# A change to a kernel

A Trainium2 kernel in raw Bass for eight cores. Each change is traced through the code before it is run; then its result is given, and at the end why.

## The inputs

From the reference program:

~~~python
kernel_name = 'mk_adaln_ffn_d1_seqx_r8_1b8680'
~~~

The reference program's inputs, by name, type and shape, before any split over the cores:

~~~text
x: float32 [128, 32, 512]
itok_B_0_23: int32 [128]
L0_cond_W: float32 [512, 512]
L0_cond_b: float32 [512]
L0_cond_lora_As: float32 [32, 512, 16]
L0_cond_lora_Bs: float32 [32, 16, 512]
L0_ffn_qweight_gu: uint32 [64, 2752]
L0_ffn_qzeros_gu: uint32 [4, 344]
L0_ffn_scales_gu: float32 [4, 2752]
L0_ffn_g_idx_gu: int32 [512]
L0_ffn_qweight_down: uint32 [172, 512]
L0_ffn_qzeros_down: uint32 [10, 64]
L0_ffn_scales_down: float32 [10, 512]
L0_ffn_g_idx_down: int32 [1376]
~~~

## The kernel

This version passes the check below. Parts that the changes do not touch are left out, as marked.

~~~python
from contextlib import ExitStack
import concourse.bass as bass
import numpy as np
from concourse import mybir
F32 = mybir.dt.float32
F32R = mybir.dt.float32r
I32 = mybir.dt.int32
U32 = mybir.dt.uint32
U16 = mybir.dt.uint16
U8 = mybir.dt.uint8
ALU = mybir.AluOpType
ACT = mybir.ActivationFunctionType
AX_X = mybir.AxisListType.X
CORES = 8
P = 128
D = 512
KT = D // P
F = 1376
FT = -(-F // P)
BATCHES, T = 128, 32
TOKENS = BATCHES * T // CORES
CORE_BATCHES = BATCHES // CORES
SLOTS, R = 32, 16
LB = P // R
LG = CORE_BATCHES // LB
LN = LB * T
LORA_SCALE = 2.0
NIBBLES = 8
BYTES = NIBBLES // 2
TILE_WORDS = P // NIBBLES
GU_GROUPS = D // P
D_GROUPS = F // P
GU_WORDS = F // NIBBLES
D_WORDS = D // NIBBLES
GU_BYTES = 2 * KT * F
Z_WORDS = 2 * GU_GROUPS * TILE_WORDS
LOW_NIBBLES = 0x0F0F0F0F
ALL_BITS = 0xFFFFFFFF
BIAS = -16.0
EARLY, PREPARED = 3, 2
ZEROS_OF = [range(0, 3), range(3, 7), range(7, 11)]
DOWN_ZEROS_OF = [range(0, 4), range(4, 10)]
GU_SLOTS, D_SLOTS, SUM_SLOTS, H_SLOTS = 6, 6, 3, 4
N_GROUPS = KT + FT
I_GROUP = 0
I_COUNT = I_GROUP + N_GROUPS
I_LAST = I_COUNT + N_GROUPS
I_EXPECT = I_LAST + N_GROUPS
I_SHIFT = I_EXPECT + N_GROUPS
INTS = I_SHIFT + 2
C_ONES = 0
C_BIAS = C_ONES + 2
C_GU = C_BIAS + KT
N_GU = FT * 2 * GU_GROUPS
C_D = C_GU + N_GU
N_D = KT * D_GROUPS
C_MASK = C_D + N_D
COLUMNS = C_MASK + LB
R_GU = FT * 2 * (GU_GROUPS - 1)
R_D = KT * (D_GROUPS - 1)
RATIOS = R_GU + R_D
RATIO_MAX = 4096.0
def width(m):
    return min(P, F - m * P)
FIRST_HALF, SECOND_HALF = (0, 3), (1, 2)
OUT_ORDER = FIRST_HALF + SECOND_HALF
LAST_BANK = OUT_ORDER[-1]
SCALAR_ONLY = (1, 2)
def group_of(m):
    return min(m, D_GROUPS - 1)
def adaln_ffn(nc, xT, adapter_ints, ints, wcT, columns, lora_a, lora_b, q_gu, z_gu, z_gu_rows, q_d, q_d_tail, z_d, z_d_rows,
              identity,
              s_gu_rows, s_d_rows, outT):
    with ExitStack() as ctx:
        def sb(name, shape, dt=F32):
            return ctx.enter_context(nc.sbuf_tensor(name, shape, dt))
        def sem(name):
            return ctx.enter_context(nc.semaphore(name))
        x_in = sb("x_in", [P, KT, TOKENS])
        x_hi = sb("x_hi", [P, KT, TOKENS], F32R)
        x_lo = sb("x_lo", [P, KT, TOKENS], F32R)
        wc_in = sb("wc_in", [P, KT, D])
        wc_hi = sb("wc_hi", [P, KT, D], F32R)
        wc_lo = sb("wc_lo", [P, KT, D], F32R)
        y_hi = sb("y_hi", [P, KT, TOKENS], F32R)
        y_lo = sb("y_lo", [P, KT, TOKENS], F32R)
        a_rows = sb("a_rows", [P, LG, D])
        a_sb = sb("a_sb", [P, LG, KT * P])
        b_in = sb("b_in", [P, LG, D])
        ranks = sb("ranks", [P, TOKENS])
        q_gu_sb = sb("q_gu_sb", [P, GU_BYTES // 4], U32)
        q_d_sb = sb("q_d_sb", [P, FT, D // 4], U32)
        zw_gu = sb("zw_gu", [P, 2 * GU_GROUPS * GU_WORDS], U32)
        zw_d = sb("zw_d", [P, FT, D_WORDS], U32)
        z_gu_sb = sb("z_gu_sb", [P, 2 * GU_GROUPS * F // 4], U32)
        z_d_sb = sb("z_d_sb", [P, FT, D // 4], U32)
        gu_sum = sb("gu_sum", [P, SUM_SLOTS, 2 * KT * P // 2], U16)
        d_sum = sb("d_sum", [P, SUM_SLOTS, D // 2], U16)
        gu_w = sb("gu_w", [P, GU_SLOTS, 2 * KT * P], F32R)
        d_w = sb("d_w", [P, D_SLOTS, D], F32R)
        gate = sb("gate", [P, 2, TOKENS])
        h_in = sb("h_in", [P, 2, TOKENS])
        columns_sb = sb("columns_sb", [P, COLUMNS])
        inverse = sb("inverse", [P, N_GU + N_D])
# ... lines 105 to 110 left out
        ident = sb("ident", [P, P])
        slot = sb("slot", [P, LG])
        slot_wrap = sb("slot_wrap", [P, LG])
        rows = sb("rows", [P, LG], U32)
# ... lines 115 to 120 left out
        warm = sb("warm", [P, 1])
        h_hi, h_lo = x_hi, x_lo
        rank_mask = columns_sb[:, C_MASK:]
        zw_by_group = zw_gu[:].rearrange("p (g w) -> p g w", g=GU_GROUPS)
# ... lines 125 to 127 left out
        s_gu = columns_sb[:, C_GU:C_D].rearrange("p (m h g) -> p m h g", h=2, g=GU_GROUPS)
        s_d = columns_sb[:, C_D:C_MASK].rearrange("p (j g) -> p j g", g=D_GROUPS)
        r_gu = ratios[:, 0:R_GU].rearrange("p (m h g) -> p m h g", h=2, g=GU_GROUPS - 1)
        r_d = ratios[:, R_GU:].rearrange("p (j g) -> p j g", g=D_GROUPS - 1)
        shift_main = ints_sb[:, I_SHIFT:I_SHIFT + 1].bitcast(U32)
        shift_tail = ints_sb[:, I_SHIFT + 1:I_SHIFT + 2].bitcast(U32)
# ... lines 134 to 136 left out
        psum = ctx.enter_context(nc.psum_tensor("psum", [P, 2 * KT, TOKENS], F32))
        gu_ps, down_ps = psum[:, 0:KT, :], psum[:, KT:, :]
        adapter_ints_loaded, ints_loaded = sem("adapter_ints_loaded"), sem("ints_loaded")
        columns_loaded, ident_loaded = sem("columns_loaded"), sem("ident_loaded")
        x_loaded = [sem(f"x_loaded{k}") for k in range(KT)]
        wc_loaded = [sem(f"wc_loaded{k}") for k in range(KT)]
        a_loaded = [sem(f"a_loaded{g}") for g in range(LG)]
        b_loaded = sem("b_loaded")
        z_gu_loaded = [sem(f"z_gu_loaded{i}") for i in range(3)]
        z_d_loaded = [sem(f"z_d_loaded{i}") for i in range(2)]
        q_gu_loaded = [sem(f"q_gu_loaded{i}") for i in range(3)]
        q_d_loaded = [sem(f"q_d_loaded{i}") for i in range(3)]
        warm_step, dve_step = sem("warm_step"), sem("dve_step")
        rows_made, odd_made, odd_filled, odd_taken = (sem("rows_made"), sem("odd_made"), sem("odd_filled"),
                                                      sem("odd_taken"))
        inverse_made, ratios_made, squares_made = sem("inverse_made"), sem("ratios_made"), sem("squares_made")
        x_hi_made, x_lo_made, wc_hi_made = sem("x_hi_made"), sem("x_lo_made"), sem("wc_hi_made")
        wc_lo_made = sem("wc_lo_made")
        a_turned, a_made = sem("a_turned"), sem("a_made")
        ranks_filled, ranks_made = sem("ranks_filled"), sem("ranks_made")
        cond_filled, y_hi_made, y_lo_made = sem("cond_filled"), sem("y_hi_made"), sem("y_lo_made")
        gu_summed, gu_made = sem("gu_summed"), sem("gu_made")
        d_summed, d_made = sem("d_summed"), sem("d_made")
        gu_filled = [sem(f"gu_filled{b}") for b in range(KT)]
        gu_passed = [sem(f"gu_passed{b}") for b in range(KT)]
        down_filled = [sem(f"down_filled{j}") for j in range(KT)]
        down_passed = [sem(f"down_passed{j}") for j in range(KT)]
        h_hi_made, h_lo_made = sem("h_hi_made"), sem("h_lo_made")
        last_h_hi_made, last_h_lo_made = sem("last_h_hi_made"), sem("last_h_lo_made")
        out_made, out_stored = sem("out_made"), sem("out_stored")
        group_rows_made, zeros_gathered = sem("group_rows_made"), sem("zeros_gathered")
        scale_rows_made, scales_gathered = sem("scale_rows_made"), sem("scales_gathered")
        w_scaled, w_hi_made, w_lo_made = sem("w_scaled"), sem("w_hi_made"), sem("w_lo_made")
        general_filled, general_gated, general_h_made = (sem("general_filled"), sem("general_gated"),
                                                         sem("general_h_made"))
        dw_scaled, dw_hi_made, dw_lo_made = sem("dw_scaled"), sem("dw_hi_made"), sem("dw_lo_made")
        general_done = sem("general_done")
        def in_both_forms(engine, run):
            engine.wait_ge(odd_taken, 1)
            odd_count = engine.value_load(odd_rows_i[0:1, 0:1], min_val=0, max_val=P * (N_GROUPS + RATIOS))
            with engine.If(odd_count < 1):
                run(True)
            with engine.Else():
                run(False)
        def gu_bank(m, half):
            return m % 2 * 2 + half
        def gu_turn(m, g):
            return m // 2 * GU_GROUPS + g
        def gu_words(m):
            return slice(m * 2 * KT * P // 4, (m * P + width(m)) * 2 * KT // 4)
        def q_of(m, dt):
            return q_gu_sb[:, gu_words(m)].bitcast(dt).rearrange("p (g n) -> p g n", g=GU_GROUPS)
        def zeros_words(tiles):
            return slice(tiles.start * Z_WORDS, min(tiles.stop * Z_WORDS, 2 * GU_GROUPS * GU_WORDS))
        def z_of(m, dt):
            words = slice(m * 2 * Z_WORDS, m * 2 * Z_WORDS + KT * width(m) // 2)
            return z_gu_sb[:, words].bitcast(dt).rearrange("p (g n) -> p g n", g=GU_GROUPS)
        def general_z_of(m, dt):
            words = slice(m * 2 * P // 4, (m * P + width(m)) * 2 // 4)
            return z_by_group[:, :, words].bitcast(dt)
        block = ctx.enter_context(nc.Block())
        @block.sync
        def _(sp):
            def load_q_gu(i, tiles):
                words = slice(gu_words(tiles.start).start, gu_words(tiles.stop - 1).stop)
                for part in range(2):
                    sp.dma_start(q_gu_sb[part * P // 2:(part + 1) * P // 2, words], q_gu[:, words]
                                 ).then_inc(q_gu_loaded[i], 16)
            def load_z_gu(i):
                words = zeros_words(ZEROS_OF[i])
                sp.dma_start(zw_gu[:, words], z_gu[:, words]).then_inc(z_gu_loaded[i], 16)
            def load_z_d(i):
                tiles = DOWN_ZEROS_OF[i]
                words = slice(tiles.start * D_WORDS, tiles.stop * D_WORDS)
                sp.dma_start(zw_d[:, tiles.start:tiles.stop, :].rearrange("p g w -> p (g w)"), z_d[:, words]
                             ).then_inc(z_d_loaded[i], 16)
            def load_q_d(i, tiles):
                words = slice(tiles.start * D // 4, tiles.stop * D // 4)
                for part in range(2):
                    rows = slice(part * P // 2, (part + 1) * P // 2)
                    sp.dma_start(q_d_sb[rows, tiles.start:tiles.stop, :].rearrange("p m n -> p (m n)"), q_d[:, words]
                                 ).then_inc(q_d_loaded[i], 16)
            def load_q_d_tail():
                n = width(FT - 1) // 2
                for part in range(2):
                    sp.dma_start(q_d_sb[part * n:(part + 1) * n, FT - 1, :], q_d_tail).then_inc(q_d_loaded[2], 16)
            for k in range(KT):
                sp.dma_start(x_in[:, k, :], xT[k * P:(k + 1) * P, :]).then_inc(x_loaded[k], 16)
            sp.dma_start(columns_sb[:], columns).then_inc(columns_loaded, 16)
            sp.dma_start(ints_sb[:], ints).then_inc(ints_loaded, 16)
            load_z_gu(0)
            load_q_gu(0, range(0, EARLY))
            load_z_d(0)
            load_z_gu(1)
            sp.wait_ge(b_loaded, 16 * LG)
            load_q_d(0, range(0, EARLY))
            load_q_gu(1, range(EARLY, 2 * EARLY))
            load_q_d(1, range(EARLY, FT - 1))
            load_z_d(1)
            load_z_gu(2)
            load_q_gu(2, range(2 * EARLY, FT))
            load_q_d_tail()
            for i, j in enumerate(OUT_ORDER):
                sp.wait_ge(out_made, i + 1)
                sp.dma_start(outT[j * P:(j + 1) * P, :], x_in[:, j, :]).then_inc(out_stored, 16)
            sp.wait_ge(out_stored, 16 * KT)
        @block.gpsimd
        def _(pool):
            pool.memset(warm[:], 0.0).then_inc(warm_step, 1)
            def gather(out, table, rows_of, loaded):
                pool.indirect_dma_start(out, None, table, bass.IndirectOffsetOnAxis(ap=rows_of, axis=0)
                                        ).then_inc(loaded, 16)
            def make_ratios():
                pool.wait_ge(inverse_made, 1)
                inverse_gu = inverse[:, 0:N_GU].rearrange("p (m g) -> p m g", g=GU_GROUPS)
                scale_gu = columns_sb[:, C_GU:C_D].rearrange("p (m g) -> p m g", g=GU_GROUPS)
                inverse_d = inverse[:, N_GU:].rearrange("p (j g) -> p j g", g=D_GROUPS)
                pool.tensor_tensor(ratios[:, 0:R_GU].rearrange("p (m g) -> p m g", g=GU_GROUPS - 1),
                                   scale_gu[:, :, 0:GU_GROUPS - 1], inverse_gu[:, :, 1:], ALU.mult
                                   ).then_inc(ratios_made, 1)
                pool.tensor_tensor(r_d, s_d[:, :, 0:D_GROUPS - 1], inverse_d[:, :, 1:], ALU.mult
                                   ).then_inc(ratios_made, 1)
                pool.wait_ge(ratios_made, 2)
                pool.tensor_tensor(squares[:], ratios[:], ratios[:], ALU.mult).then_inc(squares_made, 1)
            def gate_up_weights(m):
                n = 2 * KT * width(m)
                if m >= GU_SLOTS:
                    old = m - GU_SLOTS
                    pool.wait_ge(gu_filled[gu_bank(old, 1)], gu_turn(old, GU_GROUPS))
                pool.wait_ge(gu_summed, m + 1)
                pool.tensor_scalar(gu_w[:, m % GU_SLOTS, 0:n], gu_sum[:, m % SUM_SLOTS, 0:n // 2].bitcast(U8),
                                   1.0, BIAS, ALU.mult, ALU.add).then_inc(gu_made, 1)
            def down_weights(m):
                n = width(m)
                if m >= D_SLOTS:
                    pool.wait_ge(down_filled[LAST_BANK], m - D_SLOTS + 1)
                pool.wait_ge(d_summed, m + 1)
                pool.tensor_scalar(d_w[0:n, m % D_SLOTS, :], d_sum[0:n, m % SUM_SLOTS, :].bitcast(U8),
                                   1.0, BIAS, ALU.mult, ALU.add).then_inc(d_made, 1)
            pool.wait_ge(rows_made, 1)
            for g in range(LG):
# ... lines 278 to 283 left out
            def form(is_regular):
                def h_high(m):
                    n, bank = width(m), gu_bank(m, 1)
                    pool.wait_ge(gu_passed[bank], gu_turn(m, GU_GROUPS))
                    if m >= H_SLOTS:
                        pool.wait_ge(down_filled[LAST_BANK], m - H_SLOTS + 1)
                    pool.tensor_scalar(h_hi[0:n, m % H_SLOTS], h_in[0:n, m % 2], 1.0, 0.0, ALU.mult, ALU.add
                                       ).then_inc(h_hi_made, 1)
                def h_low(m, h):
                    n = width(m)
                    pool.wait_ge(h_hi_made, m + 1)
                    pool.tensor_tensor(h_lo[0:n, m % H_SLOTS], h_in[0:n, h],
                                       h_hi[0:n, m % H_SLOTS].bitcast(F32), ALU.subtract).then_inc(h_lo_made, 1)
                if is_regular:
                    gate_up_weights(2)
# ... lines 299 to 304 left out
                    down_weights(FT - 1)
                else:
                    pool.wait_ge(group_rows_made, 1)
                    for k in range(KT):
# ... lines 309 to 321 left out
        def _(act):
# ... lines 323 to 329 left out
            def x_high(k):
                act.wait_ge(x_loaded[k], 16)
                act.activation(x_hi[:, k, :], x_in[:, k, :], ACT.Copy).then_inc(x_hi_made, 1)
            def w_high(k):
                act.wait_ge(wc_loaded[k], 16)
                act.activation(wc_hi[:, k, :], wc_in[:, k, :], ACT.Copy).then_inc(wc_hi_made, 1)
            def take_adapters(g):
                act.wait_ge(a_turned, g + 1)
                act.activation(a_sb[:, g, :], gu_ps[:, g, :], ACT.Copy).then_inc(a_made, 1)
# ... lines 339 to 344 left out
            def form(is_regular):
                def y_high(j):
                    act.wait_ge(cond_filled, j + 1)
                    act.activation(y_hi[:, j, :], down_ps[:, j, :], ACT.Identity,
                                   bias=bias_col[:, j:j + 1]).then_inc(y_hi_made, 1)
                def pass_gate(m, g):
                    n, bank = width(m), gu_bank(m, 0)
                    act.wait_ge(gu_filled[bank], gu_turn(m, g + 1))
                    act.activation(gu_ps[0:n, bank, :], gu_ps[0:n, bank, :], ACT.Copy,
                                   scale=r_gu[0:n, m, 0, g:g + 1]).then_inc(gu_passed[bank], 1)
                def silu(m):
                    n, bank = width(m), gu_bank(m, 0)
                    act.wait_ge(gu_filled[bank], gu_turn(m, GU_GROUPS))
                    if m >= 2:
                        act.wait_ge(gu_passed[gu_bank(m, 1)], gu_turn(m, 0))
                    act.activation(gate[0:n, m % 2], gu_ps[0:n, bank, :], ACT.Silu,
                                   scale=s_gu[0:n, m, 0, GU_GROUPS - 1:GU_GROUPS]).then_inc(gu_passed[bank], 1)
                def pass_down(m, j):
                    act.wait_ge(down_filled[j], m + 1)
                    act.activation(down_ps[:, j, :], down_ps[:, j, :], ACT.Copy,
                                   scale=r_d[:, j, m:m + 1]).then_inc(down_passed[j], 1)
                for j in range(KT - 1):
                    y_high(j)
                if is_regular:
                    act.wait_ge(ratios_made, 2)
                    for m in range(FT):
# ... lines 371 to 378 left out
                        if 3 <= m < FT - 1:
                            for j in SECOND_HALF:
                                pass_down(m - 3, j)
                        if 2 <= m < FT - 1:
# ... lines 383 to 385 left out
                    pass_gate(FT - 1, 2)
                    for j in SECOND_HALF:
                        pass_down(FT - 4, j)
                    silu(FT - 1)
                    for j in OUT_ORDER:
                        pass_down(FT - 3, j)
                else:
                    y_high(KT - 1)
                    act.wait_ge(gu_made, PREPARED)
                    for m in range(FT):
# ... lines 396 to 403 left out
                        act.wait_ge(general_h_made, m + 1)
                        act.activation(h_hi[0:n, m % H_SLOTS], h_in[0:n, 0], ACT.Copy).then_inc(h_hi_made, 1)
            in_both_forms(act, form)
        @block.vector
        def _(dve):
            steps = [0]
            def settle(instruction):
                steps[0] += 1
                instruction.then_inc(dve_step, 1)
                dve.wait_ge(dve_step, steps[0])
            def x_low(k):
                dve.wait_ge(x_hi_made, k + 1)
                dve.tensor_tensor(x_lo[:, k, :], x_in[:, k, :], x_hi[:, k, :].bitcast(F32),
                                  ALU.subtract).then_inc(x_lo_made, 1)
            def w_low(k):
                dve.wait_ge(wc_hi_made, k + 1)
                dve.tensor_tensor(wc_lo[:, k, :], wc_in[:, k, :], wc_hi[:, k, :].bitcast(F32),
                                  ALU.subtract).then_inc(wc_lo_made, 1)
            def adapter_rows():
                dve.wait_ge(adapter_ints_loaded, 16)
                slots = adapter_ints_sb[:, 0:LG]
                rank = adapter_ints_sb[:, LG:].to_broadcast([P, LG])
                settle(dve.tensor_scalar(slot_wrap[:], slots, 0.0, float(SLOTS), ALU.is_lt, ALU.mult))
                settle(dve.tensor_tensor(slot[:], slots, slot_wrap[:], ALU.add))
                settle(dve.tensor_scalar(slot[:], slot[:], 0.0, float(SLOTS - 1), ALU.max, ALU.min))
                dve.scalar_tensor_tensor(rows[:], slot[:], float(R), rank, ALU.mult, ALU.add).then_inc(rows_made, 1)
            def check_groups():
                dve.wait_ge(ints_loaded, 16)
                groups = ints_sb[:, I_GROUP:I_GROUP + N_GROUPS]
                settle(dve.scalar_tensor_tensor(group_wrap[:], groups, 0.0, ints_sb[:, I_COUNT:I_COUNT + N_GROUPS],
                                                ALU.is_lt, ALU.mult))
                settle(dve.tensor_tensor(group[:], groups, group_wrap[:], ALU.add))
                settle(dve.scalar_tensor_tensor(group[:], group[:], 0.0, ints_sb[:, I_LAST:I_LAST + N_GROUPS],
                                                ALU.max, ALU.min))
                dve.tensor_tensor(unequal[:, 0:N_GROUPS], group[:], ints_sb[:, I_EXPECT:I_EXPECT + N_GROUPS],
                                  ALU.not_equal)
            def invert_scales():
                dve.wait_ge(columns_loaded, 16)
                dve.reciprocal(inverse[:], columns_sb[:, C_GU:C_MASK]).then_inc(inverse_made, 1)
            def count_odd():
                dve.wait_ge(squares_made, 1)
                settle(dve.tensor_scalar(in_range[:], squares[:], RATIO_MAX ** -2, RATIO_MAX ** 2, ALU.max, ALU.min))
                settle(dve.tensor_tensor(unequal[:, N_GROUPS:], squares[:], in_range[:], ALU.not_equal))
                dve.reduce_sum(odd[:], unequal[:], axis=AX_X).then_inc(odd_made, 1)
            def flip(words):
                settle(dve.tensor_scalar(words, words, ALL_BITS, None, ALU.bitwise_xor))
            def unpack_low(apart, packed):
                dve.tensor_scalar(apart[:, 0], packed, LOW_NIBBLES, None, ALU.bitwise_and)
            def unpack_high(apart, packed):
                return dve.tensor_scalar(apart[:, 1], packed, 4, LOW_NIBBLES, ALU.logical_shift_right,
                                         ALU.bitwise_and)
            def gate_up_zeros(tiles):
                of = width(tiles.start) // NIBBLES
                words = slice(tiles.start * Z_WORDS, tiles.start * Z_WORDS + len(tiles) * 2 * GU_GROUPS * of)
                return (z_gu_sb[:, 2 * words.start:2 * words.stop].rearrange("p (t h c) -> p h t c", h=2, c=of),
                        zw_gu[:, words].rearrange("p (t c) -> p t c", c=of))
            def general_gate_up_zeros(g, of, words):
                return (z_by_group[:, g, 2 * words.start:2 * words.stop].rearrange("p (t h c) -> p h t c", h=2, c=of),
                        zw_by_group[:, g, words].rearrange("p (t c) -> p t c", c=of))
            def down_zeros(tiles):
                ms = slice(tiles.start, tiles.stop)
                return (z_d_sb[:, ms].rearrange("p m (j h c) -> p h (m j) c", h=2, c=TILE_WORDS),
                        zw_d[:, ms].rearrange("p m (j c) -> p (m j) c", c=TILE_WORDS))
            def prepare_gate_up_zeros(i):
                dve.wait_ge(z_gu_loaded[i], 16)
                flip(zw_gu[:, zeros_words(ZEROS_OF[i])])
                full = range(ZEROS_OF[i].start, min(ZEROS_OF[i].stop, FT - 1))
                unpack_low(*gate_up_zeros(full))
                if full != ZEROS_OF[i]:
                    unpack_low(*gate_up_zeros(range(FT - 1, FT)))
                    unpack_high(*gate_up_zeros(range(FT - 1, FT)))
                settle(unpack_high(*gate_up_zeros(full)))
            def prepare_down_zeros(i):
                dve.wait_ge(z_d_loaded[i], 16)
                flip(zw_d[:, DOWN_ZEROS_OF[i].start:DOWN_ZEROS_OF[i].stop])
                unpack_low(*down_zeros(DOWN_ZEROS_OF[i]))
                settle(unpack_high(*down_zeros(DOWN_ZEROS_OF[i])))
            def unpack_gate_up(m):
                dve.wait_ge(q_gu_loaded[min(m // EARLY, 2)], 32)
                words = q_gu_sb[:, gu_words(m)]
                settle(dve.tensor_scalar(words, words, shift_main, LOW_NIBBLES, ALU.logical_shift_right,
                                         ALU.bitwise_and))
            def unpack_down(m):
                n = width(m)
                dve.wait_ge(q_d_loaded[0 if m < EARLY else 1 if m < FT - 1 else 2], 32)
                settle(dve.tensor_scalar(q_d_sb[0:n, m], q_d_sb[0:n, m],
                                         (shift_tail if m == FT - 1 else shift_main)[0:n], LOW_NIBBLES,
                                         ALU.logical_shift_right, ALU.bitwise_and))
            def sum_gate_up(m):
                n = KT * width(m)
                unpack_gate_up(m)
                if m >= SUM_SLOTS:
                    dve.wait_ge(gu_made, m - SUM_SLOTS + 1)
                dve.tensor_tensor(gu_sum[:, m % SUM_SLOTS, 0:n].rearrange("p (g n) -> p g n", g=GU_GROUPS),
                                  q_of(m, U16), z_of(m, U16), ALU.add).then_inc(gu_summed, 1)
            def sum_down(m):
                n = width(m)
                unpack_down(m)
                if m >= SUM_SLOTS:
                    dve.wait_ge(d_made, m - SUM_SLOTS + 1)
                dve.tensor_tensor(d_sum[0:n, m % SUM_SLOTS], q_d_sb[0:n, m].bitcast(U16),
                                  z_d_sb[0:n, group_of(m)].bitcast(U16), ALU.add).then_inc(d_summed, 1)
            def ranks_masked(g):
                tokens = slice(g * LN, (g + 1) * LN)
                dve.wait_ge(ranks_filled, g + 1)
                dve.tensor_tensor(ranks[:, tokens].rearrange("p (b t) -> p b t", t=T),
                                  gu_ps[:, 2 + g, 0:LN].rearrange("p (b t) -> p b t", t=T),
                                  rank_mask.unsqueeze(2).to_broadcast([P, LB, T]), ALU.mult
                                  ).then_inc(ranks_made, 1)
            adapter_rows()
# ... lines 514 to 529 left out
            def form(is_regular):
                steps[0] = before_forms
                def y_low(j):
                    dve.wait_ge(y_hi_made, j + 1)
                    dve.scalar_tensor_tensor(y_lo[:, j, :], down_ps[:, j, :], bias_col[:, j:j + 1],
                                             y_hi[:, j, :].bitcast(F32), ALU.add, ALU.subtract).then_inc(y_lo_made, 1)
                def pass_up(m, g):
                    n, bank = width(m), gu_bank(m, 1)
                    dve.wait_ge(gu_filled[bank], gu_turn(m, g + 1))
                    dve.tensor_scalar(gu_ps[0:n, bank, :], gu_ps[0:n, bank, :], r_gu[0:n, m, 1, g:g + 1], None,
                                      ALU.mult).then_inc(gu_passed[bank], 1)
                def inner(m):
                    n, bank = width(m), gu_bank(m, 1)
                    dve.wait_ge(gu_filled[bank], gu_turn(m, GU_GROUPS))
                    dve.wait_ge(gu_passed[gu_bank(m, 0)], gu_turn(m, GU_GROUPS))
                    if m >= 2:
                        dve.wait_ge(h_lo_made, m - 1)
                    dve.scalar_tensor_tensor(h_in[0:n, m % 2], gu_ps[0:n, bank, :],
                                             s_gu[0:n, m, 1, GU_GROUPS - 1:GU_GROUPS], gate[0:n, m % 2],
                                             ALU.mult, ALU.mult).then_inc(gu_passed[bank], 1)
                def pass_down(m, j):
                    dve.wait_ge(down_filled[j], m + 1)
                    dve.tensor_scalar(down_ps[:, j, :], down_ps[:, j, :], r_d[:, j, m:m + 1], None,
                                      ALU.mult).then_inc(down_passed[j], 1)
                for j in range(KT - 1):
                    y_low(j)
                if is_regular:
                    for m in range(FT):
                        pass_up(m, 0)
                        if m == 0:
                            y_low(KT - 1)
                        if m >= 1:
                            pass_up(m - 1, 2)
                        pass_up(m, 1)
                        if m + 2 < FT:
                            sum_gate_up(m + 2)
                        if m >= 1:
                            inner(m - 1)
                            sum_down(m - 1)
                        if 2 <= m < FT - 1 and m - 2 not in SCALAR_ONLY:
                            pass_down(m - 2, 3)
                        if m == 3:
                            prepare_down_zeros(1)
                        if m == 4:
                            prepare_gate_up_zeros(2)
                    pass_up(FT - 1, 2)
                    sum_down(FT - 1)
                    m = FT - 1
                    n = width(m)
                    inner(m)
                    dve.wait_ge(gu_passed[gu_bank(m, 1)], gu_turn(m, GU_GROUPS))
                    dve.wait_ge(down_filled[LAST_BANK], m - H_SLOTS + 1)
                    dve.tensor_copy(h_hi[0:n, m % H_SLOTS], h_in[0:n, m % 2]).then_inc(last_h_hi_made, 1)
                    dve.wait_ge(last_h_hi_made, 1)
                    dve.tensor_tensor(h_lo[0:n, m % H_SLOTS], h_in[0:n, m % 2],
                                      h_hi[0:n, m % H_SLOTS].bitcast(F32), ALU.subtract
                                      ).then_inc(last_h_lo_made, 1)
                    for j in OUT_ORDER:
                        dve.wait_ge(down_filled[j], FT)
                        dve.scalar_tensor_tensor(x_in[:, j, :], down_ps[:, j, :], s_d[:, j, D_GROUPS - 1:],
                                                 x_in[:, j, :], ALU.mult, ALU.add).then_inc(out_made, 1)
                else:
                    y_low(KT - 1)
                    dve.wait_ge(z_gu_loaded[2], 16)
                    dve.wait_ge(z_d_loaded[1], 16)
                    dve.tensor_copy(group_rows[:], group[:]).then_inc(group_rows_made, 1)
                    dve.wait_ge(zeros_gathered, 16 * (KT + FT))
                    flip(zw_gu[:])
                    flip(zw_d[:])
                    full = slice(0, (FT - 1) * 2 * TILE_WORDS)
                    rest = slice(full.stop, 2 * GU_WORDS)
                    for g in range(GU_GROUPS):
                        unpack_low(*general_gate_up_zeros(g, TILE_WORDS, full))
                        unpack_high(*general_gate_up_zeros(g, TILE_WORDS, full))
                        unpack_low(*general_gate_up_zeros(g, width(FT - 1) // NIBBLES, rest))
                        unpack_high(*general_gate_up_zeros(g, width(FT - 1) // NIBBLES, rest))
                    unpack_low(*down_zeros(range(FT)))
                    settle(unpack_high(*down_zeros(range(FT))))
                    for m in range(FT):
                        n = width(m)
                        if m >= 1:
                            dve.wait_ge(general_done, m)
                        dve.tensor_scalar(scale_rows[:], group[:, 0:KT], float(GU_GROUPS * m), None, ALU.add
                                          ).then_inc(scale_rows_made, 1)
                        if m >= PREPARED:
                            unpack_gate_up(m)
                        w = general_w[:, 0:2 * KT * n]
                        w_by_group = w.rearrange("p (g n) -> p g n", g=GU_GROUPS)
                        settle(dve.scalar_tensor_tensor(w_by_group, q_of(m, U8), BIAS, general_z_of(m, U8), ALU.add, ALU.add))
                        dve.wait_ge(scales_gathered, 16 * (KT + 1) * (m + 1))
                        dve.tensor_tensor(w_by_group, w_by_group,
                                          general_s.rearrange("p (g n) -> p g n", g=GU_GROUPS)[:, :, 0:2 * n],
                                          ALU.mult).then_inc(w_scaled, 1)
                        dve.wait_ge(w_hi_made, m + 1)
                        dve.tensor_tensor(gu_w[:, 1, 0:2 * KT * n], w, gu_w[:, 0, 0:2 * KT * n].bitcast(F32),
                                          ALU.subtract).then_inc(w_lo_made, 1)
                        unpack_down(m)
                        settle(dve.scalar_tensor_tensor(general_d[0:n], q_d_sb[0:n, m].bitcast(U8), BIAS,
                                                        z_d_sb[0:n, m].bitcast(U8), ALU.add, ALU.add))
                        dve.tensor_tensor(general_d[0:n], general_d[0:n], general_sd[0:n], ALU.mult
                                          ).then_inc(dw_scaled, 1)
                        dve.wait_ge(dw_hi_made, m + 1)
                        dve.tensor_tensor(d_w[0:n, 1, :], general_d[0:n], d_w[0:n, 0, :].bitcast(F32),
                                          ALU.subtract).then_inc(dw_lo_made, 1)
                        dve.wait_ge(general_filled, 2 * m + 2)
                        dve.wait_ge(general_gated, m + 1)
                        dve.tensor_tensor(h_in[0:n, 0], gate[0:n, 0], gu_ps[0:n, 1, :], ALU.mult
                                          ).then_inc(general_h_made, 1)
                    dve.wait_ge(general_done, FT)
                    for j in OUT_ORDER:
                        dve.tensor_tensor(x_in[:, j, :], x_in[:, j, :], down_ps[:, j, :], ALU.add).then_inc(out_made, 1)
            in_both_forms(dve, form)
        @block.tensor
        def _(pe):
            def split_product(out, w_hi, w_lo, v_hi, v_lo, start, stop):
                pe.matmul(out, w_hi, v_hi, start=start, stop=False)
                pe.matmul(out, w_hi, v_lo, start=False, stop=False)
                return pe.matmul(out, w_lo, v_hi, start=False, stop=stop)
            def cond_part(k, w, v, w_made, v_made):
                pe.wait_ge(*w_made)
                pe.wait_ge(*v_made)
                for j in range(KT):
                    pe.matmul(down_ps[:, j, :], w[:, k, j * P:(j + 1) * P], v[:, k, :],
                              start=(k == 0 and w is wc_hi and v is x_hi), stop=False)
            def cond_high(k):
                cond_part(k, wc_hi, x_hi, (wc_hi_made, k + 1), (x_hi_made, k + 1))
                cond_part(k, wc_hi, x_lo, (wc_hi_made, k + 1), (x_lo_made, k + 1))
            def cond_low(k):
                cond_part(k, wc_lo, x_hi, (wc_lo_made, k + 1), (x_hi_made, k + 1))
            def turn_adapters(g):
                pe.wait_ge(a_loaded[g], 16)
                for k in range(KT):
                    part = slice(k * P, (k + 1) * P)
                    mm = pe.transpose(gu_ps[:, g, part], a_rows[:, g, part], ident[:])
                mm.then_inc(a_turned, 1)
            cond_high(0)
            cond_low(0)
            cond_high(1)
            cond_low(1)
            cond_high(2)
# ... lines 670 to 674 left out
            for g in range(LG):
                pe.wait_ge(a_made, g + 1)
                for k in range(KT):
                    mm = pe.matmul(gu_ps[:, 2 + g, 0:LN], a_sb[:, g, k * P:(k + 1) * P],
                                   x_in[:, k, g * LN:(g + 1) * LN], start=(k == 0), stop=(k == KT - 1))
                mm.then_inc(ranks_filled, 1)
            pe.wait_ge(odd_made, 1)
            pe.matmul(gu_ps[0:1, 0, 0:2], odd[:], ones, start=True, stop=True).then_inc(odd_filled, 1)
            cond_low(3)
            def adapters_up(j):
                for g in range(LG):
                    tokens = slice(g * LN, (g + 1) * LN)
                    pe.wait_ge(ranks_made, g + 1)
                    mm = pe.matmul(down_ps[:, j, tokens], b_in[:, g, j * P:(j + 1) * P], ranks[:, tokens],
                                   start=False, stop=(g == LG - 1))
                mm.then_inc(cond_filled, 1)
            pe.wait_ge(b_loaded, 16 * LG)
            for j in range(KT - 1):
                adapters_up(j)
            def form(is_regular):
                def gate_up(m, g):
                    n, t = width(m), gu_turn(m, g)
                    if g == 0:
                        pe.wait_ge(gu_made, m + 1)
                    if m == 0:
                        pe.wait_ge(y_lo_made, g + 1)
                    for half in range(2):
                        bank = gu_bank(m, half)
                        out = gu_ps[0:n, bank, :]
                        at = (g * 2 + half) * n
                        w = gu_w[:, m % GU_SLOTS, at:at + n]
                        if t > 0:
                            pe.wait_ge(gu_passed[bank], t)
                        pe.matmul(out, w, y_hi[:, g, :], start=(g == 0), stop=False, skip_group_check=(g > 0))
                        pe.matmul(out, w, y_lo[:, g, :], start=False, stop=True, skip_group_check=(g > 0)
                                  ).then_inc(gu_filled[bank], 1)
                def down_weight(m, j):
                    return d_w[0:width(m), m % D_SLOTS, j * P:(j + 1) * P]
                def down_high(m, j):
                    if m == FT - 1:
                        pe.wait_ge(last_h_hi_made, 1)
                    else:
                        pe.wait_ge(h_hi_made, m + 1)
                    pe.wait_ge(d_made, m + 1)
                    if 1 <= m < D_GROUPS:
                        pe.wait_ge(down_passed[j], m)
                    pe.matmul(down_ps[:, j, :], down_weight(m, j), h_hi[0:width(m), m % H_SLOTS], start=(m == 0),
                              stop=False, skip_group_check=(m > 0))
                def down_low(m, j):
                    if m == FT - 1:
                        pe.wait_ge(last_h_lo_made, 1)
                    else:
                        pe.wait_ge(h_lo_made, m + 1)
                    pe.matmul(down_ps[:, j, :], down_weight(m, j), h_lo[0:width(m), m % H_SLOTS], start=False,
                              stop=True, skip_group_check=(m > 0)).then_inc(down_filled[j], 1)
                def down(m, js):
                    for j in js:
                        down_high(m, j)
                        down_low(m, j)
                if is_regular:
                    for m in range(FT):
                        gate_up(m, 0)
                        if m == 0:
                            adapters_up(KT - 1)
                        if m >= 1:
                            gate_up(m - 1, 2)
                        gate_up(m, 1)
                        if m >= 1:
                            gate_up(m - 1, 3)
                        if 3 <= m < FT - 1:
                            down(m - 3, SECOND_HALF)
                        if 2 <= m < FT - 1:
                            down(m - 2, FIRST_HALF)
                    m = FT - 1
                    gate_up(m, 2)
                    down(m - 3, SECOND_HALF)
                    gate_up(m, 3)
                    down(m - 2, OUT_ORDER)
                    down(m - 1, FIRST_HALF)
                    down_high(m, 0)
                    down(m - 1, (1,))
                    down_low(m, 0)
                    down(m, (3,))
                    down(m - 1, (2,))
                    down(m, SECOND_HALF)
                else:
                    adapters_up(KT - 1)
                    pe.wait_ge(y_lo_made, KT)
                    for m in range(FT):
                        n = width(m)
                        pe.wait_ge(w_lo_made, m + 1)
                        for half in range(2):
                            for k in range(KT):
                                at = (k * 2 + half) * n
                                mm = split_product(gu_ps[0:n, half, :], gu_w[:, 0, at:at + n], gu_w[:, 1, at:at + n],
                                                   y_hi[:, k, :], y_lo[:, k, :], k == 0, k == KT - 1)
                            mm.then_inc(general_filled, 1)
                        pe.wait_ge(dw_lo_made, m + 1)
                        pe.wait_ge(h_lo_made, m + 1)
                        for j in range(KT):
                            part = slice(j * P, (j + 1) * P)
                            mm = split_product(down_ps[:, j, :], d_w[0:n, 0, part], d_w[0:n, 1, part],
                                               h_hi[0:n, m % H_SLOTS], h_lo[0:n, m % H_SLOTS], m == 0, m == FT - 1)
                        mm.then_inc(general_done, 1)
            in_both_forms(pe, form)
def int_constants():
    p = np.arange(P)
    ints = np.zeros((P, INTS), np.int32)
    groups = np.array([GU_GROUPS] * KT + [D_GROUPS] * FT)
    ints[:, I_COUNT:I_COUNT + N_GROUPS] = groups
    ints[:, I_LAST:I_LAST + N_GROUPS] = groups - 1
    ints[:, I_EXPECT:I_EXPECT + N_GROUPS] = [*range(KT), *map(group_of, range(FT))]
    ints[:, I_GROUP:I_GROUP + N_GROUPS] = ints[:, I_EXPECT:I_EXPECT + N_GROUPS]
    ints[:, I_SHIFT] = 4 * (p >= P // 2)
    ints[:, I_SHIFT + 1] = 4 * (p >= width(FT - 1) // 2)
    return ints
def tile_order(a, axis):
    a = np.moveaxis(np.asarray(a), axis, -1)
    n = a.shape[-1]
    cut = n // P * P
    parts = []
    for part, words in ((a[..., :cut], TILE_WORDS), (a[..., cut:], (n - cut) // NIBBLES)):
        if part.shape[-1]:
            by_nibble = part.reshape(*a.shape[:-1], -1, words, BYTES, 2)
            parts.append(np.moveaxis(by_nibble, -1, -3).reshape(*a.shape[:-1], -1))
    return np.moveaxis(np.concatenate(parts, -1), -1, axis)
def by_bytes(words):
    r, n = words.shape
    return np.ascontiguousarray(words).view(np.uint8).reshape(r, n, BYTES).transpose(0, 2, 1).reshape(r * BYTES, n)
def kernel(**inputs):
    import concourse.bacc as bacc
    from concourse.bass_utils import run_bass_kernel_spmd
    a = {name: np.asarray(v) for name, v in inputs.items()}
    tiles = [slice(m * P, m * P + width(m)) for m in range(FT)]
    half_tile = P // 2
    q = tile_order(a["L0_ffn_qweight_gu"].reshape(-1, 2, F), 2).reshape(-1, 2 * F)
    q = by_bytes(q).reshape(GU_GROUPS, half_tile, 2, F)
    q_gu = np.concatenate([q[..., t].transpose(1, 0, 2, 3).reshape(half_tile, -1) for t in tiles], 1)
    z = a["L0_ffn_qzeros_gu"].reshape(GU_GROUPS, 2, GU_WORDS)
    words = [slice(t.start // NIBBLES, t.stop // NIBBLES) for t in tiles]
    s_gu = tile_order(a["L0_ffn_scales_gu"].reshape(GU_GROUPS, 2, F), 2)
    s_gu_rows = np.zeros((FT, GU_GROUPS, 2 * P), np.float32)
    s_d = tile_order(a["L0_ffn_scales_down"], 1)
    q = tile_order(a["L0_ffn_qweight_down"], 1)
    q_d = np.concatenate([by_bytes(q[w]) for w in words[:-1]], 1)
# ... lines 820 to 824 left out
    s_col = np.ones((P, FT, 2, GU_GROUPS), np.float32)
    for m, t in enumerate(tiles):
        n = width(m)
        ints[:n, I_GROUP + KT + m] = gidx_d[t]
        s_col[:n, m] = s_gu[:, :, t].transpose(2, 1, 0)
        s_gu_rows[m, :, :2 * n] = s_gu[:, :, t].reshape(GU_GROUPS, -1)
    columns[:, C_GU:C_D] = s_col.reshape(P, -1)
    columns[:, C_D:C_MASK] = s_d.reshape(D_GROUPS, KT, P).transpose(2, 1, 0).reshape(P, -1)
    columns[:, C_MASK:] = LORA_SCALE * (np.arange(LB) == np.arange(P)[:, None] // R)
    shared = {
# ... lines 835 to 840 left out
        "z_gu": np.tile(np.concatenate([z[..., w].reshape(-1) for w in words]), (P, 1)),
# ... lines 842 to 844 left out
        "z_d": np.tile(a["L0_ffn_qzeros_down"].reshape(-1), (P, 1)),
        "z_d_rows": a["L0_ffn_qzeros_down"],
        "identity": np.eye(P, dtype=np.float32),
        "s_gu_rows": s_gu_rows.reshape(FT * GU_GROUPS, 2 * P),
        "s_d_rows": s_d,
    }
    x = a["x"].reshape(CORES, TOKENS, D)
    slots = a["itok_B_0_23"].reshape(CORES, LG, LB)
    order = ("xT", "adapter_ints", "ints", "wcT", "columns", "lora_a", "lora_b", "q_gu", "z_gu", "z_gu_rows", "q_d",
             "q_d_tail", "z_d", "z_d_rows", "identity", "s_gu_rows", "s_d_rows")
    maps = []
    for core in range(CORES):
        own_ints = np.concatenate([np.repeat(slots[core], R, axis=1).T, np.arange(P)[:, None] % R], 1)
        own = {"xT": tile_order(x[core].T, 0), "adapter_ints": own_ints.astype(np.int32)}
        maps.append({name: np.ascontiguousarray(v) for name, v in {**own, **shared}.items()})
    nc = bacc.Bacc("TRN2", target_bir_lowering=False)
    args = [nc.dram_tensor(name, maps[0][name].shape, mybir.dt.from_np(maps[0][name].dtype),
                           kind="ExternalInput").ap() for name in order]
    out = nc.dram_tensor("outT", (D, TOKENS), F32, kind="ExternalOutput").ap()
    adaln_ffn(nc, *args, out)
    result = run_bass_kernel_spmd(nc, maps, core_ids=list(range(CORES)))
    out = np.stack([np.asarray(result.results[core]["outT"]).T for core in range(CORES)])
    place = np.argsort(tile_order(np.arange(D), 0))
    return np.ascontiguousarray(out[..., place]).reshape(BATCHES, T, D)
~~~

## The check

Each version is built for the chip and then run in the instruction-level simulator with its race detector on. The run must end, and the outputs must be finite and agree with the reference within bounds. A version can fail by a data race, a semaphore race, a deadlock, NaN or inf, wrong values, a read of memory that it has not written, or a refusal by the build. The simulator fills memory that was never written with NaN and refuses most reads of bytes that still belong to an earlier tile.

## Change 1, to the kernel above

~~~diff
--- before.py
+++ after.py
@@ -65,6 +65,8 @@
 FIRST_HALF, SECOND_HALF = (0, 3), (1, 2)
 OUT_ORDER = FIRST_HALF + SECOND_HALF
 LAST_BANK = OUT_ORDER[-1]
+HALVES = (slice(0, TOKENS // 2), slice(TOKENS // 2, TOKENS))
+OUT_PARTS = [(j, slice(0, TOKENS)) for j in OUT_ORDER[:-1]] + [(LAST_BANK, tokens) for tokens in HALVES]
 SCALAR_ONLY = (1, 2)
 def group_of(m):
     return min(m, D_GROUPS - 1)
@@ -163,7 +165,7 @@
         down_passed = [sem(f"down_passed{j}") for j in range(KT)]
         h_hi_made, h_lo_made = sem("h_hi_made"), sem("h_lo_made")
         last_h_hi_made, last_h_lo_made = sem("last_h_hi_made"), sem("last_h_lo_made")
-        out_made, out_stored = sem("out_made"), sem("out_stored")
+        last_bank_filled, out_made, out_stored = sem("last_bank_filled"), sem("out_made"), sem("out_stored")
         group_rows_made, zeros_gathered = sem("group_rows_made"), sem("zeros_gathered")
         scale_rows_made, scales_gathered = sem("scale_rows_made"), sem("scales_gathered")
         w_scaled, w_hi_made, w_lo_made = sem("w_scaled"), sem("w_hi_made"), sem("w_lo_made")
@@ -236,10 +238,10 @@
             load_z_gu(2)
             load_q_gu(2, range(2 * EARLY, FT))
             load_q_d_tail()
-            for i, j in enumerate(OUT_ORDER):
+            for i, (j, tokens) in enumerate(OUT_PARTS):
                 sp.wait_ge(out_made, i + 1)
-                sp.dma_start(outT[j * P:(j + 1) * P, :], x_in[:, j, :]).then_inc(out_stored, 16)
-            sp.wait_ge(out_stored, 16 * KT)
+                sp.dma_start(outT[j * P:(j + 1) * P, tokens], x_in[:, j, tokens]).then_inc(out_stored, 16)
+            sp.wait_ge(out_stored, 16 * len(OUT_PARTS))
         @block.gpsimd
         def _(pool):
             pool.memset(warm[:], 0.0).then_inc(warm_step, 1)
@@ -584,10 +586,13 @@
                     dve.tensor_tensor(h_lo[0:n, m % H_SLOTS], h_in[0:n, m % 2],
                                       h_hi[0:n, m % H_SLOTS].bitcast(F32), ALU.subtract
                                       ).then_inc(last_h_lo_made, 1)
-                    for j in OUT_ORDER:
-                        dve.wait_ge(down_filled[j], FT)
-                        dve.scalar_tensor_tensor(x_in[:, j, :], down_ps[:, j, :], s_d[:, j, D_GROUPS - 1:],
-                                                 x_in[:, j, :], ALU.mult, ALU.add).then_inc(out_made, 1)
+                    for j, tokens in OUT_PARTS:
+                        if j == LAST_BANK:
+                            dve.wait_ge(last_bank_filled, 1 + HALVES.index(tokens))
+                        else:
+                            dve.wait_ge(down_filled[j], FT)
+                        dve.scalar_tensor_tensor(x_in[:, j, tokens], down_ps[:, j, tokens], s_d[:, j, D_GROUPS - 1:],
+                                                 x_in[:, j, tokens], ALU.mult, ALU.add).then_inc(out_made, 1)
                 else:
                     y_low(KT - 1)
                     dve.wait_ge(z_gu_loaded[2], 16)
@@ -636,8 +641,9 @@
                         dve.tensor_tensor(h_in[0:n, 0], gate[0:n, 0], gu_ps[0:n, 1, :], ALU.mult
                                           ).then_inc(general_h_made, 1)
                     dve.wait_ge(general_done, FT)
-                    for j in OUT_ORDER:
-                        dve.tensor_tensor(x_in[:, j, :], x_in[:, j, :], down_ps[:, j, :], ALU.add).then_inc(out_made, 1)
+                    for j, tokens in OUT_PARTS:
+                        dve.tensor_tensor(x_in[:, j, tokens], x_in[:, j, tokens], down_ps[:, j, tokens], ALU.add
+                                          ).then_inc(out_made, 1)
             in_both_forms(dve, form)
         @block.tensor
         def _(pe):
@@ -731,6 +737,14 @@
                     for j in js:
                         down_high(m, j)
                         down_low(m, j)
+                def last_bank():
+                    m = FT - 1
+                    slot, w = m % H_SLOTS, down_weight(m, LAST_BANK)
+                    for tokens in HALVES:
+                        pe.matmul(down_ps[:, LAST_BANK, tokens], w, h_hi[0:width(m), slot, tokens], start=False,
+                                  stop=False, skip_group_check=True)
+                        pe.matmul(down_ps[:, LAST_BANK, tokens], w, h_lo[0:width(m), slot, tokens], start=False,
+                                  stop=True, skip_group_check=True).then_inc(last_bank_filled, 1)
                 if is_regular:
                     for m in range(FT):
                         gate_up(m, 0)
@@ -751,12 +765,14 @@
                     gate_up(m, 3)
                     down(m - 2, OUT_ORDER)
                     down(m - 1, FIRST_HALF)
-                    down_high(m, 0)
+                    for j in FIRST_HALF:
+                        down_high(m, j)
+                    for j in FIRST_HALF:
+                        down_low(m, j)
                     down(m - 1, (1,))
-                    down_low(m, 0)
-                    down(m, (3,))
+                    down(m, (1,))
                     down(m - 1, (2,))
-                    down(m, SECOND_HALF)
+                    last_bank()
                 else:
                     adapters_up(KT - 1)
                     pe.wait_ge(y_lo_made, KT)
~~~

### Trace

1. The diff, hunk by hunk.
 - Constants: `HALVES` is slices 0:256 and 256:512, since `TOKENS` = 128*32/8 = 512. `OUT_PARTS` is (0, all), (3, all), (1, all), (2, 0:256), (2, 256:512), because `OUT_ORDER` = (0,3,1,2) and `LAST_BANK` = 2.
 - Semaphores: one new name, `last_bank_filled`.
 - SP: five stores instead of four, final wait 16*5 = 80 on `out_stored`.
 - DVE regular tail: five output operations. The last two wait for `last_bank_filled` 1 and 2, in place of `down_filled[2]` at 11.
 - DVE general tail: five additions over `OUT_PARTS`.
 - PE: new `last_bank()`, four matmuls into `down_ps[:, 2, half]`.
 - PE regular tail: `down_high(10, j)` for 0 and 3, then `down_low(10, j)` for 0 and 3, then `down(9,(1,))`, `down(10,(1,))`, `down(9,(2,))`, `last_bank()`.

2. Output counts. In the regular form DVE increments `out_made` once per part: 1 (bank 0), 2 (bank 3), 3 (bank 1), 4 and 5 (halves of bank 2). SP waits for `i + 1` = 1..5 with the same list, so each store reads the slice just made. The general form also gives 5. Only the DVE increments this semaphore, and each store waits for a prefix of its in-order increments. Five stores at 16 give 80, and the only printed wait on `out_stored` is for the full sum. The counts agree.

3. Does the store of x_in[:, 2, 0:256] meet the DVE write of x_in[:, 2, 256:512]? The bytes are 0..1023 and 1024..2047 of the row, disjoint. The destination columns of `outT` are disjoint too. Nothing remains there.

4. `HALVES.index(tokens)`: slices compare by value, so the indices are 0 and 1 and the waits are 1 and 2. `slot` and `w` inside `last_bank` are locals and do not disturb the `slot` buffer used by `adapter_rows`. Both branches of `in_both_forms` are built; `last_bank_filled` is used only in the regular one, by both PE and DVE, and the general one waits for `general_done` at `FT` instead.

5. Are the operands of `last_bank` ready? FT = ceil(1376/128) = 11, so m = 10, width 96, h slot 10 % 4 = 2, d_w slot 10 % 6 = 4.
 - h_hi: `down_high(10, 0)` waits `last_h_hi_made` at 1 earlier on the same queue.
 - h_lo: `down_low(10, 0)` waits `last_h_lo_made` at 1 earlier.
 - weights: `pe.wait_ge(d_made, m + 1)` at 11 precedes.
 - bank scaling: `if 1 <= m < D_GROUPS` with D_GROUPS = 10 excludes m = 10, so the removed `down_high(10, 2)` had no `down_passed` wait to lose. `down(9,(2,))` waits `down_passed[2]` at 9, met by ACT's `pass_down(FT - 3, j)`, the ninth pass.
 All reads have an ordered producer.

6. Reordering of banks 0 and 3: `down(9, FIRST_HALF)` precedes both highs, so each bank's accumulation is tile 9, then high 10, then low 10. Bank 1 gets tile 9, then 10. Could a cycle form? DVE produces `last_h_hi_made` after waiting `down_filled[2]` >= 10-4+1 = 7, that is, tiles 0 to 6. PE issues `down(7, SECOND_HALF)` before the tail, so this is met. DVE then makes h_lo with no new dependence on PE. There is no cycle.

7. `down_filled[2]` now stops at 10. Printed waits on it: Pool's `down_weights(10)` needs 10-6+1 = 5; the last `h_high` in DVE needs 7; ACT's `pass_down(8, 2)` needs 9. The old wait for 11 was only in the DVE tail and is replaced. Part of the ACT and Pool loops is left out, but their visible calls need no 11. For banks 0, 3 and 1, `down_low` still brings the count to 11.

8. Accumulation bits. The halves use `start=False`. Bank 2 had its bits set over all 512 columns by tile 0 and every following tile, and a TensorE write without the first flag adds there. Two matmuls per half add hi and lo over disjoint columns. The sum per element equals the previous one. Values are sound, shapes are [128,256] against 96-row operands, and fp32r is as before.

9. Bank 2 in time. PSUM tensor [128, 8, 512] fp32 has 2048 bytes per middle index, so `down_ps[:, 2, :]` is exactly one bank (index 6). Both halves lie in that bank, in all four quadrants. PE order:
 - high, low into 0:256; the low increments `last_bank_filled` to 1;
 - high, low into 256:512; the low increments it to 2.
 DVE: `dve.wait_ge(last_bank_filled, 1)` and then reads `down_ps[:, 2, 0:256]`. Is there anything that makes PE's second pair wait for this DVE read, or the read wait for that pair? In `last_bank` there is no wait between halves. DVE's wait is satisfied by the first half alone. Nothing orders the two matmuls on 256:512 with the DVE read of 0:256.

10. Do disjoint columns save it? The Trainium skill's PSUM page states that a TensorE write and a VectorE read in one bank and quadrant collide even at disjoint columns of that bank, and that the guard must be by bank and quadrant, not by address. All 128 partitions are used by both sides, so no quadrant separation exists. Here the guard is by address.

11. Could the DVE simply be late? It first handles banks 0, 3 and 1, each roughly (512+120)/0.96 ≈ 658 ns from PSUM. Bank 0 fills about five 512-column matmuls (≈1.08 us) before bank 1 completes, bank 3 about four before. DVE then finishes bank 1 about 0.9 us after bank 1 fills. PE by then has run `down(9,(2,))` (≈430 ns), the first half (≈220 ns), and ends the second near 870 ns. The margin is tens of nanoseconds and is a matter of luck, not a semaphore. A detector judging by ordering reports it regardless; one judging only by overlap in time might miss it.

12. The other new DVE access: the second half waits `last_bank_filled` at 2, after all PE writes, and is ordered. In the general form `general_done` at 11 covers every matmul before any read. For banks 0, 3 and 1 the DVE reads after count 11 of the bank, and no PE write to those banks follows. So the conflict is confined to the first half of bank 2.

13. Weighing: counts, values, operands and progress all hold. The one fault is the unordered pair in PSUM bank 6, PE writing columns 256:512 while DVE may read 0:256. With a race detector on, a PSUM bank conflict is the expected report; the remaining doubt is that the timing estimate puts the read just after the writes.

Verdict before the run: it fails with a data race (chance of passing: 24 in 100).

### Result

The version failed with a data race.

~~~text
PsumBankConflict: PSUM bank conflict (core 0): DVE READ(psum) and the earlier PE WRITE(psum) both use PSUM bank 6, partitions 0-31, and nothing orders them: the earlier instruction is PE instruction #339 and engine DVE is only synchronized with PE instructions through #337.
Prior Instruction I-2046 :  PE Matmult out=[dt.float32@psum_set+3328:[[4096, 128], [1, 256]]] in=[dt.float32r@x_lo_set+1280:[[2048, 96], [1, 256]], dt.float32r@d_w_set+2304:[[3072, 96], [1, 128]]] start_tensor_calc=False stop_tensor_calc=True tile_size=(128, 128) tile_position=(0, 0)  update:S[last_bank_filled]++1
Current Instruction I-1110 : DVE TensorScalarPtr wait:S[last_bank_filled]>=1 out=[dt.float32@x_in_set+1024:[[2048, 128], [1, 256]]] in=[dt.float32@psum_set+3072:[[4096, 128], [1, 256]], dt.float32@columns_sb_set+123:[[142, 128], [1, 1]], dt.float32@x_in_set+1024:[[2048, 128], [1, 256]]] op0=AluOpType.mult reverse0=False op1=AluOpType.add reverse1=False apply_transpose=False is_tensor_scalar_addr=False is_scalar_tensor_tensor=True is_tensor_tensor_scan=False negate_second_output=False  update:S[out_made]++1
~~~

## Trying a fix

Step 9 found this pair. Offset 3328 is bank 6, columns 256:512, written by PE #339; `last_bank_filled>=1` orders the DVE read at offset 3072 only through #337. The read must wait for count 2; waiting there keeps both output halves and their separate stores.

~~~diff
--- before.py
+++ after.py
@@ -589,5 +589,5 @@
                     for j, tokens in OUT_PARTS:
                         if j == LAST_BANK:
-                            dve.wait_ge(last_bank_filled, 1 + HALVES.index(tokens))
+                            dve.wait_ge(last_bank_filled, len(HALVES))
                         else:
                             dve.wait_ge(down_filled[j], FT)
~~~

`last_bank()` increments `last_bank_filled` twice, so both DVE reads of bank 6 now follow all four matmuls of that function, and no PE write to the bank comes later. PE waits for neither read, so no cycle arises. `out_made` still reaches 5 and `out_stored` 80. The arithmetic is unchanged. The remaining risk is a second fault in the reordered tail that this conflict hid; steps 5 to 8 make one unlikely. Chance of passing: 95 in 100.

The patched version passed the check.

The pass confirms that waiting for `last_bank_filled` at 2 removes the reported conflict and that the tail's counts still close; the patched version was not run on a chip. It cures the fault, since both DVE reads follow PE's last write to the bank. It gives up DVE's start on the first half during PE's second pair. "The read must wait for count 2" is too strong: a PE wait for `out_made` at 4 before the second pair would also order them.

## Why change 1 failed

The rule is in the message and in the Trainium skill's PSUM page: accesses by two engines are guarded by bank and quadrant, and disjoint columns do not help.

Before the change, DVE's output operation in the regular form read bank 2 of `down_ps` only after `down_filled[2]` reached 11, which PE's last write to that bank raised.

On a chip an actual overlap raises a collision error, and reads mostly return wrong data. Whether these two overlap in time was not run.

The trace in hindsight. The forecast was right. Step 9 decided it, by setting the wait for 1 against PE's unguarded second pair, and step 10 supplied the bank and quadrant rule.

Step 11's timing was an estimate that used general matmul and DVE formulas for these operands; no run shows it. The result settles its doubt about the checker: the missing order was reported. It does not settle whether the accesses overlap on silicon. Step 7's list of printed waits on `down_filled[2]` leaves out the one in Pool's `h_high`, which needs at most 7, so its conclusion stands. Step 7 partly rested on left-out ACT and Pool loops, but the fault does not depend on them, and the patched version passed with `down_filled[2]` still ending at 10.

To carry over. When a PSUM output is split by columns so that a reader can start on the first part, check that the reader is ordered with every TensorE write still to come in the same bank and quadrants, not only with those to the columns it reads.
